# A change to a kernel

A Trainium2 kernel in raw Bass. Each change is traced through the code before it is run; then its result is given, and at the end why.

## The inputs

The reference program's inputs, by name, type and shape:

~~~text
x: float32 [16, 256, 256]
ctx_1024: float32 [16, 77, 256]
L0_xattn_W_q: float32 [256, 1024]
L0_xattn_W_k: float32 [256, 64]
L0_xattn_W_v: float32 [256, 64]
L0_xattn_W_o: float32 [1024, 256]
L0_ffn_w1: float32 [256, 1024]
L0_ffn_b1: float32 [1024]
L0_ffn_w2: float32 [1024, 256]
L0_ffn_b2: float32 [256]
L1_xattn_w_q: float32 [256, 256]
L1_xattn_w_kv: float32 [256, 512]
L1_xattn_w_proj: float32 [256, 256]
L1_xattn_w_rel: float32 [1, 16]
L1_ffn_ln_gamma: float32 [256]
L1_ffn_ln_beta: float32 [256]
L1_ffn_mu: float32 [256, 16, 16]
L1_ffn_scale: float32 [1]
L1_ffn_w1: float32 [16, 256, 64]
L1_ffn_b1: float32 [16, 64]
L1_ffn_w2: float32 [16, 64, 256]
L1_ffn_b2: float32 [16, 256]
~~~

## The kernel

This version passes the check below. Parts that the changes do not touch are left out, as marked.

~~~python
from contextlib import ExitStack
import numpy as np
import concourse.bass as bass
from concourse import mybir
ALU = mybir.AluOpType
ACT = mybir.ActivationFunctionType
AX = mybir.AxisListType.X
F32 = mybir.dt.float32
F32R = mybir.dt.float32r
BF16 = mybir.dt.bfloat16
P = 128
B = 16
N = 256
NC = N // P
D = 256
DC = D // P
# ... lines 17 to 23 left out
FC = FF // P
E = 16
S = 16
HID = 64
# ... lines 28 to 31 left out
def at_least(eng, sem, value):
    if not isinstance(value, int) or value > 0:
        eng.wait_ge(sem, value)
# ... lines 35 to 40 left out
        self.engine, self.ticks = engine, ticks
def fp32_of(ap):
    return ap.bitcast(F32)
# ... lines 44 to 50 left out
    def sem(self, name):
        self.sems.append(self.nc.alloc_semaphore(f"{self.prefix}_{name}"))
        return self.sems[-1]
# ... lines 54 to 59 left out
    at = 0
# ... lines 61 to 66 left out
def prologue(nc, d, st):
# ... lines 68 to 71 left out
    with ExitStack() as stack:
# ... lines 73 to 94 left out
        def _(sp):
            sp.dma_start(ctx_in[:, :, :], d["ctx"][0:G].rearrange("b k e -> k b e")).then_inc(ctx_read, 16)
            sp.dma_start(st.ident[:, :], d["ident"]).then_inc(ident_in, 16)
# ... lines 98 to 117 left out
        def _(pe):
            pe.wait_ge(ident_in, 16)
            def transpose_ctx(g):
                pe.wait_ge(ctx_read, g * 16 + 16)
                for c in range(DC):
                    at_least(pe, ctxT_lo, g * DC + c - DC + 1)
                    for b in range(G):
                        last = nc.tensor.transpose(ctxT_ps[c][:, b * SK:(b + 1) * SK],
                                                   ctx_in[0:SK, b, c * P:(c + 1) * P], st.ident[0:SK, 0:SK])
# ... lines 127 to 154 left out
        def _(act):
# ... lines 156 to 159 left out
            for t, (out, lo, hi) in enumerate(((wk[0][:, :, 0:DK0], 0, DK0), (wk[0][:, :, DK0:P], 0, DK0),
# ... lines 161 to 163 left out
                if t == 2:
                    nc.scalar.mul(out, w_raw[:, :, lo:hi], DK1 ** -0.5).then_inc(w_hi, 1)
# ... lines 166 to 187 left out
        def _(dve):
            for t, (i, a, b, lo, hi) in enumerate(((wk, 0, DK0, 0, DK0), (wk, DK0, P, 0, DK0),
# ... lines 190 to 193 left out
                if t == 2:
                    for c in range(DC):
                        op = nc.vector.scalar_tensor_tensor(i[1][:, c, a:b], w_raw[:, c, lo:hi], DK1 ** -0.5,
                                                            fp32_of(i[0][:, c, a:b]), ALU.mult, ALU.subtract)
# ... lines 198 to 227 left out
class LayerNorm:
    def __init__(self, nc, m, st):
        self.nc, self.st = nc, st
# ... lines 231 to 254 left out
    def normalise(self, dve, f, read, reads):
        dve.wait_ge(self.rstd_ready, f + 1)
        at_least(dve, read, reads * f)
        for q in range(NC):
            self.nc.vector.tensor_scalar(self.xn[:, q, :], x_rows(self.st, f, q), self.mean_var[:, q, 0:1],
                                         self.rstd[:, q:q + 1], ALU.subtract, ALU.mult).then_inc(self.ready, 1)
def attention0(nc, d, st):
    with ExitStack() as stack:
# ... lines 263 to 268 left out
        scale = dk ** -0.5
# ... lines 270 to 275 left out
        RING = 4
# ... lines 277 to 283 left out
        ex = [m.sb(f"ex{i}", [P, 2 * NC, SK]) for i in range(RING)]
        rsum = [m.sb(f"rsum{i}", [P, 2 * NC]) for i in range(RING)]
        rinv = [m.sb(f"rinv{i}", [P, 2 * NC]) for i in range(RING)]
# ... lines 287 to 302 left out
        xt_psum, xt_hi, xt_lo = m.sem("xt_psum"), m.sem("xt_hi"), m.sem("xt_lo")
# ... lines 304 to 306 left out
        sum_ready, inv_ready, p_ready = m.sem("sum_ready"), m.sem("inv_ready"), m.sem("p_ready")
# ... lines 308 to 359 left out
        def _(pe):
            def transpose_x(f):
                for c in range(DC):
# ... lines 363 to 365 left out
                    for q in range(NC):
                        last = nc.tensor.transpose(q_bank[c][:, q * P:(q + 1) * P],
                                                   ln.xn[:, q, c * P:(c + 1) * P], st.ident[:, :])
                    last.then_inc(xt_psum, 1)
# ... lines 370 to 397 left out
            def transpose_p(g, t):
                pe.wait_ge(p_ready, HP * g + min(t + 2, HP))
                at_least(pe, pt_lo, HP * g + t - 1)
                for h in range(2):
                    for q in range(NC):
                        last = nc.tensor.transpose(t_bank[t % 2][:, h * N + q * P:h * N + (q + 1) * P],
                                                   prob[:, q, (2 * t + h) * SK:(2 * t + h) * SK + P], st.ident[:, :])
# ... lines 405 to 429 left out
            def batch(f, front, back, following):
# ... lines 431 to 442 left out
                if following:
                    transpose_x(f + 1)
                if back:
# ... lines 446 to 450 left out
                    if following:
# ... lines 452 to 457 left out
                if following:
# ... lines 459 to 468 left out
        def _(act):
            nc.scalar.copy(wq[0][:, :, :], raw_weights(0)).then_inc(w_hi, 1)
            def transposed_x(f):
                for c in range(DC):
                    act.wait_ge(xt_psum, DC * f + c + 1)
                    nc.scalar.copy(xT[0][:, c, :], q_bank[c][:, 0:N]).then_inc(xt_hi, 1)
            def batch(f, front, back, following):
                g = f - 1
                for t in range(HP + 1):
# ... lines 478 to 485 left out
                    if following and t == HP:
# ... lines 487 to 495 left out
                if following:
                    scale_queries(f + 1, 0)
            def exponentials(f, t):
                act.wait_ge(mx_ready, HP * f + t + 1)
                at_least(act, p_ready, HP * f + t - RING + 1)
                for r in range(2 * NC):
                    last = nc.scalar.activation(ex[t % RING][:, r, :], s_bank[t % 2][:, r * SK:(r + 1) * SK], ACT.Exp,
                                                bias=mx[t % 2][:, r:r + 1])
                last.then_inc(ex_ready, 1)
            def scale_queries(f, c):
                act.wait_ge(q_psum, CH * f + c + 1)
                at_least(act, s_psum, HP * f + (c - 1) * PC)
                nc.scalar.mul(qT[c % 2][:, :], q_bank[c % 2][:, 0:N], scale).then_inc(q_ready, 1)
# ... lines 509 to 516 left out
        def _(dve):
# ... lines 518 to 527 left out
            def add_up(f, t):
                dve.wait_ge(ex_ready, HP * f + t + 1)
                nc.vector.tensor_reduce(rsum[t % RING][:, :], ex[t % RING][:, :, :], AX, ALU.add).then_inc(sum_ready, 1)
            def invert(f, t):
                dve.wait_ge(sum_ready, HP * f + t + 1)
                at_least(dve, p_ready, HP * f + t - RING + 1)
                nc.vector.reciprocal(rinv[t % RING][:, :], rsum[t % RING][:, :]).then_inc(inv_ready, 1)
# ... lines 535 to 538 left out
            def batch(f, front, back, following):
                g = f - 1
                for t in range(HP + 2):
                    if front and 1 <= t <= HP:
                        find_maxima(f, t - 1)
                    if following and t == HP:
# ... lines 545 to 550 left out
                    if following and t == LN_STEP:
# ... lines 552 to 558 left out
                    if following and t == LN_STEP + 2:
                        ln.normalise(dve, f + 1, xt_psum, DC)
# ... lines 561 to 569 left out
            def constants_of_the_scores():
                dve.wait_ge(c_in, 16)
                nc.vector.tensor_copy(ident16[:, :], st.ident[:, :])
                nc.vector.tensor_copy(causal16[:, :], causal_raw[:, :]).then_inc(c_ready, 1)
            ln.statistics(dve, 0)
            ln.normalise(dve, 0, xt_psum, DC)
# ... lines 576 to 580 left out
        def _(pool):
# ... lines 582 to 584 left out
            def lay_out_keys(f, c):
# ... lines 586 to 588 left out
                nc.gpsimd.tensor_tensor(keys[:, c, :, :], k.to_broadcast([P, KH, SK]), mask, ALU.mult).then_inc(keys_ready, 1)
# ... lines 590 to 600 left out
            def batch(f, front, back, following):
# ... lines 602 to 606 left out
                if front:
                    for t in range(HP):
                        if following and t == max(LN_STEP - 1, 0):
                            ln.inverse_deviation(pool, f + 1)
                        wait_apart(poolt, inv_ready, HP * f + t + 1)
                        if back:
                            wait_apart(poolt, t_psum, HP * g + t + 1)
                        e = ex[t % RING][:, :, :].rearrange("p (q h) k -> p q h k", q=NC)
                        w = rinv[t % RING][:, :].rearrange("p (q h) -> p q h", q=NC).unsqueeze(3).to_broadcast([P, NC, 2, SK])
                        out = prob[:, :, t * PAIR:(t + 1) * PAIR].rearrange("p q (h k) -> p q h k", h=2)
                        nc.gpsimd.tensor_tensor(out, e, w, ALU.mult).then_inc(p_ready, 1)
                        if KC > 1 and t == HP // 2:
                            lay_out_values(f, 0)
                            if following:
# ... lines 621 to 627 left out
def attention1(nc, d, st):
    UNITS = 5
    with ExitStack() as stack:
# ... lines 631 to 643 left out
        RING = 4
        mx = [m.sb(f"mx{i}", [P, 2 * NC]) for i in range(2)]
        ex = [m.sb(f"ex{i}", [P, 2 * NC, SK]) for i in range(RING)]
        rsum = [m.sb(f"rsum{i}", [P, 2 * NC]) for i in range(RING)]
        rinv = [m.sb(f"rinv{i}", [P, 2 * NC]) for i in range(RING)]
# ... lines 649 to 664 left out
        xt_psum, xt_hi, xt_lo = m.sem("xt_psum"), m.sem("xt_hi"), m.sem("xt_lo")
# ... lines 666 to 671 left out
        sum_ready, inv_ready, p_ready = m.sem("sum_ready"), m.sem("inv_ready"), m.sem("p_ready")
# ... lines 673 to 749 left out
        def _(pe):
            def transpose_x(f):
                pe.wait_ge(ln.ready, NC * f + NC)
                at_least(pe, q_lo, f)
                for c in range(DC):
                    for q in range(NC):
                        last = nc.tensor.transpose(xq_bank[:, c * N + q * P:c * N + (q + 1) * P],
                                                   ln.xn[:, q, c * P:(c + 1) * P], st.ident[:, :])
                last.then_inc(xt_psum, 1)
# ... lines 759 to 781 left out
            def transpose_p(g, u):
# ... lines 783 to 785 left out
                for j in range(2):
                    for q in range(NC):
                        at = j * N + q * P
                        if u == TAIL_UNIT:
                            last = nc.tensor.transpose(t_bank[n % 2][0:TAILS, at:at + P],
                                                       tails[g % 2][:, q, j * TAILS:(j + 1) * TAILS], st.ident[:, :])
                        else:
                            t = CHUNKS[u][j]
                            last = nc.tensor.transpose(t_bank[n % 2][:, at:at + P],
                                                       prob[:, q, t * P:(t + 1) * P], st.ident[:, :])
# ... lines 796 to 844 left out
        def _(act):
            def transposed_x(f):
                act.wait_ge(xt_psum, f + 1)
# ... lines 848 to 852 left out
            def exponentials(f, t):
                n = HP * f + t
                act.wait_ge(mx_ready, n + 1)
                at_least(act, p_ready, 2 * (n - RING + 1))
                if t % 2 == 0:
                    at_least(act, sum_ready, sums_added(n - RING))
                for r in range(2 * NC):
                    total = {} if t % 2 == 0 else dict(accum_out=rsum[t % RING][:, r:r + 1])
                    last = nc.scalar.activation(ex[t % RING][:, r, :], s_bank[t % 2][:, r * SK:(r + 1) * SK], ACT.Exp,
# ... lines 862 to 891 left out
        def _(dve):
# ... lines 893 to 896 left out
            def constants_of_the_scores():
                dve.wait_ge(c_in, 16 * 3)
                nc.vector.tensor_copy(slope[:, 0, :], w_rel[:, :].to_broadcast([H, SK])).then_inc(c_step, 1)
                nc.vector.tensor_tensor(slope[:, 1, :], w_rel[:, :].to_broadcast([H, SK]), neg_k[:, :], ALU.mult).then_inc(c_step, 1)
# ... lines 901 to 920 left out
            def add_up(f, t):
                n = HP * f + t
                dve.wait_ge(ex_ready, n + 1)
                nc.vector.tensor_reduce(rsum[t % RING][:, :], ex[t % RING][:, :, :], AX, ALU.add).then_inc(sum_ready, 1)
            def invert(f, t):
# ... lines 926 to 930 left out
                at_least(dve, p_ready, 2 * (n - RING + 1))
                nc.vector.reciprocal(rinv[t % RING][:, :], rsum[t % RING][:, :]).then_inc(inv_ready, 1)
# ... lines 933 to 949 left out
            for f in STAGES:
                for t in range(HP):
# ... lines 952 to 972 left out
                    if t == 7 and here(f + 2):
                        ln.normalise(dve, f + 2, xt_psum, 1)
        @block.gpsimd
        def _(pool):
            def weigh(f, t):
                n = HP * f + t
                pool.wait_ge(inv_ready, n + 1)
                if f > 0 and t % 2 == 0:
                    pool.wait_ge(t_psum, UNITS * (f - 1) + unit_of(t) + 1)
                e = ex[t % RING][:, :, :].rearrange("p (q h) k -> p q h k", q=NC)
                w = rinv[t % RING][:, :].rearrange("p (q h) -> p q h", q=NC).unsqueeze(3)
                main = prob[:, :, t * P:(t + 1) * P].rearrange("p q (h k) -> p q h k", h=2)
                tail = tails[f % 2][:, :, t * 2 * TAIL:(t + 1) * 2 * TAIL].rearrange("p q (h k) -> p q h k", h=2)
                nc.gpsimd.tensor_tensor(main, e[:, :, :, 0:MAIN], w.to_broadcast([P, NC, 2, MAIN]), ALU.mult).then_inc(p_ready, 1)
                nc.gpsimd.tensor_tensor(tail, e[:, :, :, MAIN:SK], w.to_broadcast([P, NC, 2, TAIL]), ALU.mult).then_inc(p_ready, 1)
            def lay_out_values(g):
# ... lines 989 to 993 left out
                for part in range(2):
                    main = vmain[i][part][:, :].rearrange("p (t n) -> p t n", n=160)[:, :, 0:2 * DK1]
                    nc.gpsimd.tensor_tensor(main.rearrange("p t (h e) -> p t h e", h=2),
                                            vd[i][:, part, :].rearrange("p (t h e) -> p t h e", t=HP, h=2),
                                            st.head_mask0[:, :].unsqueeze(1).unsqueeze(3).to_broadcast([P, HP, 2, DK1]), ALU.mult).then_inc(vals_ready, 1)
                    nc.gpsimd.tensor_tensor(vtail[i][part][0:TAILS, :, :].rearrange("p j (h e) -> p (j h) e", e=DK1),
                                            vt[i][0:TAILS, part, :].rearrange("p (h e) -> p h e", e=DK1),
                                            st.tail_mask[0:TAILS, :].unsqueeze(2).to_broadcast([TAILS, H, DK1]), ALU.mult).then_inc(vals_ready, 1)
# ... lines 1002 to 1014 left out
def ffn(nc, d, st):
    LAG = 3
    with ExitStack() as stack:
        m = Memory(nc, stack, "ffn")
        w1 = m.split("w1", [P, DC, FC, P])
        w2 = m.split("w2", [P, FC, D])
# ... lines 1021 to 1025 left out
        RING = 3
        hid = [m.sb(f"hid{i}", [P, N]) for i in range(2)]
        hT = [m.split(f"hT{i}", [P, N]) for i in range(RING + 1)]
# ... lines 1029 to 1032 left out
        xt_psum, xt_hi, xt_lo = m.sem("xt_psum"), m.sem("xt_hi"), m.sem("xt_lo")
# ... lines 1034 to 1055 left out
        def _(pe):
            def transpose_x(f):
                pe.wait_ge(ln.ready, NC * f + NC)
                for c in range(DC):
                    at_least(pe, xt_lo, DC * (f - 1) + c + 1)
                    for q in range(NC):
                        last = nc.tensor.transpose(xt_bank[c][:, q * P:(q + 1) * P],
                                                   ln.xn[:, q, c * P:(c + 1) * P], st.ident[:, :])
                    last.then_inc(xt_psum, 1)
# ... lines 1065 to 1071 left out
            def down(f, t):
# ... lines 1073 to 1077 left out
                h = hT[t % (RING + 1)]
                for q in range(NC):
                    for n, (a, b) in enumerate(PASSES):
                        last = nc.tensor.matmul(o_bank[q][:, 0:D], h[a][:, q * P:(q + 1) * P], w2[b][:, t, :],
                                                start=t == 0 and n == 0, stop=t == FC - 1 and n == 2)
                last.then_inc(down_done, 1)
            def batch(f, following):
                for t in range(FC):
                    up(f, t)
                    if following and t == FC - 1:
# ... lines 1088 to 1096 left out
        def _(act):
            def transposed_x(f):
                for c in range(DC):
                    act.wait_ge(xt_psum, DC * f + c + 1)
                    nc.scalar.copy(xT[0][:, c, :], xt_bank[c][:, 0:N]).then_inc(xt_hi, 1)
            def batch(f, following):
# ... lines 1103 to 1107 left out
                if following:
                    transposed_x(f + 1)
            for i, w in enumerate((w1, w2)):
# ... lines 1111 to 1117 left out
        def _(dve):
# ... lines 1119 to 1123 left out
            def batch(f, following):
                for t in range(FC):
                    n = FC * f + t
                    h = hT[t % (RING + 1)]
                    dve.wait_ge(hid_ready, n + 1)
                    at_least(dve, down_done, n - RING)
                    nc.vector.tensor_copy(h[0][:, :], hid[t % 2][:, :]).then_inc(hid_hi, 1)
                    if t == 3 and following:
                        ln.normalise(dve, f + 1, xt_psum, DC)
                    dve.wait_ge(hid_hi, n + 1)
                    nc.vector.tensor_tensor(h[1][:, :], hid[t % 2][:, :], fp32_of(h[0][:, :]), ALU.subtract).then_inc(hid_lo, 1)
                    if t == 1 and following:
                        ln.statistics(dve, f + 1)
                if following:
# ... lines 1138 to 1143 left out
            ln.normalise(dve, 0, xt_psum, DC)
            for i, w in enumerate((w1, w2)):
# ... lines 1146 to 1153 left out
        def _(pool):
            poolt = Ticking(pool, m.sem("pool_ticks"))
            def batch(f, following):
                if following:
# ... lines 1158 to 1184 left out
ES = E * S
EC = ES // P
NORM_EPS = 1e-12
def route(nc, d, st):
    with ExitStack() as stack:
        m = Memory(nc, stack, "route")
        gamma, beta = m.sb("gamma", [P, D]), m.sb("beta", [P, D])
        scale = m.sb("scale", [P, 1])
        mu_raw = st.raw[:, 2 * DC * D:2 * DC * D + DC * ES].rearrange("p (c n) -> p c n", c=DC)
        mu_sq = m.sb("mu_sq", [P, DC, ES])
        mu_sum, mu_norm, mu_max, mu_inv = (m.sb(n, [P, EC]) for n in ("mu_sum", "mu_norm", "mu_max", "mu_inv"))
        mu_diag, mu_unit = m.sb("mu_diag", [P, EC, P]), m.sb("mu_unit", [P, DC, ES])
# ... lines 1197 to 1201 left out
        xa = [m.sb(f"xa{i}", [P, NC, D]) for i in range(2)]
        sq = m.sb("sq", [P, D])
        sumsq, length, length_min, inv_length = (m.sb(n, [P, NC]) for n in ("sumsq", "length", "length_min", "inv_length"))
        xu = m.sb("xu", [P, NC, D])
# ... lines 1206 to 1221 left out
        len_ready, lmin_ready, inv_ready, xu_ready = m.sem("len_ready"), m.sem("lmin_ready"), m.sem("inv_ready"), m.sem("xu_ready")
        xas_hi, xas_ready = m.sem("xas_hi"), m.sem("xas_ready")
        xt_psum, xt_hi, xt_lo = m.sem("xt_psum"), m.sem("xt_hi"), m.sem("xt_lo")
# ... lines 1225 to 1228 left out
        stack.callback(m.end_phase)
        block = stack.enter_context(nc.Block())
        @block.sync
        def _(sp):
            row = lambda name: d[name].rearrange("(a n) -> a n", a=1)
            sp.dma_start(gamma[:, :], row("L1_ffn_ln_gamma").broadcast_to([P, D])).then_inc(in_, 16)
            sp.dma_start(beta[:, :], row("L1_ffn_ln_beta").broadcast_to([P, D])).then_inc(in_, 16)
            sp.dma_start(scale[:, :], row("L1_ffn_scale").broadcast_to([P, 1])).then_inc(in_, 16)
            for h in range(2):
                sp.dma_start(st.b_raw[:, h * HID:(h + 1) * HID], d["L1_ffn_b1"]).then_inc(expert_in, 16)
                sp.dma_start(st.w2_raw[h * HID:(h + 1) * HID, :, :], d["L1_ffn_w2"].rearrange("e h n -> h e n")).then_inc(expert_in, 16)
            sp.dma_start(st.b_raw[:, 2 * HID:], d["L1_ffn_b2"]).then_inc(expert_in, 16)
            for c in range(DC):
                sp.dma_start(st.w1_raw[:, c, :, :], d["L1_ffn_w1"][:, c * P:(c + 1) * P, :].rearrange("e p h -> p e h")).then_inc(expert_in, 16)
            sp.wait_ge(expert_in, 112)
        @block.tensor
        def _(pe):
            def transpose_x(f):
                pe.wait_ge(xu_ready, NC * f + NC)
                for c in range(DC):
                    at_least(pe, xt_lo, DC * (f - 1) + c + 1)
                    for q in range(NC):
                        last = nc.tensor.transpose(x_bank[c][:, q * P:(q + 1) * P],
                                                   xu[:, q, c * P:(c + 1) * P], st.ident[:, :])
                    last.then_inc(xt_psum, 1)
            def logits(f, i, k):
                pe.wait_ge(xt_lo, DC * f + DC)
                at_least(pe, ex_ready, 4 * (f - 1) + 2 * k + 2)
                rows, cols = ((mu, xT[i]), (xT[i], mu))[k]
                for r in range(2):
                    for n, (c, (a, b)) in enumerate((c, ab) for c in range(DC) for ab in PASSES):
                        last = nc.tensor.matmul(l_bank[k][:, r * ES:(r + 1) * ES], rows[a][:, c, r * P:(r + 1) * P],
                                                cols[b][:, c, :], start=n == 0, stop=n == 5)
                last.then_inc(l_psum, 1)
            def transpose_weights(g):
                for k in range(2):
                    pe.wait_ge(weight_ready, 4 * g + 2 * k + 2)
                    at_least(pe, (disp_lo, comb_stored)[k], g)
                    for r in range(2):
                        for j in range(2):
                            last = nc.tensor.transpose(t_bank[k][:, j * ES + r * P:j * ES + (r + 1) * P],
                                                       weight[k][:, r, j * P:(j + 1) * P], st.ident[:, :])
                    last.then_inc(t_psum, 1)
            def slot_inputs(g, i):
                pe.wait_ge(disp_lo, g + 1)
                pe.wait_ge(xas_ready, g + 1)
                at_least(pe, slots_stored, g)
                for c in range(DC):
                    for n, (q, (a, b)) in enumerate((q, ab) for q in range(NC) for ab in PASSES):
                        last = nc.tensor.matmul(i_bank[:, c * ES:(c + 1) * ES], xaS[i][a][:, q, c * P:(c + 1) * P],
                                                disp[b][:, q, :], start=n == 0, stop=n == 5)
                last.then_inc(i_psum, 1)
            def batch(f, i, front, back, following, later, latest):
                if front:
                    logits(f, i, 0)
                if back:
                    transpose_weights(f - 1)
                if front:
                    logits(f, i, 1)
                if following:
                    transpose_x(f + 1)
                if back:
                    slot_inputs(f - 1, 1 - i)
            pe.wait_ge(const_ready, 2)
            pe.wait_ge(mu_step, 1)
            for j in range(EC):
                for c in range(DC):
                    last = nc.tensor.matmul(i_bank[:, j:j + 1], mu_sq[:, c, j * P:(j + 1) * P], ones[:, 0:1],
                                            start=c == 0, stop=c == DC - 1)
            last.then_inc(mu_psum, 1)
            pe.wait_ge(mu_step, 4)
            nc.tensor.matmul(l_bank[0][:, 0:ES], ones[:, :], mu_diag[:, :, :], start=True, stop=True).then_inc(mu_psum, 1)
            transpose_x(0)
            pe.wait_ge(mu_ready, 1)
            batch_pairs_ahead(pe, batch)
        @block.scalar
        def _(act):
            def square(f, i):
                act.wait_ge(xa_ready, f + 1)
                for q in range(NC):
# ... lines 1309 to 1314 stand in the diff
                    at_least(act, l_psum, 2 * (f - 1))
                    nc.scalar.copy(xT[i][0][:, c, :], x_bank[c][:, 0:N]).then_inc(xt_hi, 1)
            def exponentials(f, k):
                act.wait_ge(top_ready, 2 * f + k + 1)
                at_least(act, weight_ready, 4 * (f - 1) + 2 * k + 2)
                for r in range(2):
                    nc.scalar.activation(ex[k][:, r, :], l_bank[k][:, r * ES:(r + 1) * ES], ACT.Exp,
                                         bias=top[k][:, r:r + 1], accum_out=rsum[k][:, r:r + 1]).then_inc(ex_ready, 1)
            def round_x(f, i):
                at_least(act, i_psum, f - 1)
                act.wait_ge(xa_ready, f + 1)
# ... lines 1326 to 1331 stand in the diff
                    nc.scalar.copy(disp[0][:, :, :], t_bank[0][:, :].rearrange("p (q n) -> p q n", q=NC)).then_inc(disp_hi, 1)
                if front:
                    exponentials(f, 0)
                if back:
                    act.wait_ge(t_psum, 2 * g + 2)
                    nc.scalar.copy(st.comb[:, :, bass.ds(g, 1), :].rearrange("p j b n -> p (j b) n"),
                                   t_bank[1][:, :].rearrange("p (j n) -> p j n", j=EC)).then_inc(comb_stored, 1)
                if following:
                    transposed_x(f + 1, 1 - i)
                if front:
                    exponentials(f, 1)
                if later:
                    square(f + 2, i)
                if back:
                    act.wait_ge(i_psum, g + 1)
                    nc.scalar.copy(st.slots[:, :, bass.ds(g, 1), :].rearrange("p c b n -> p (c b) n"),
                                   i_bank[:, :].rearrange("p (c n) -> p c n", c=DC)).then_inc(slots_stored, 1)
# ... lines 1349 to 1369 stand in the diff
                    nc.vector.tensor_tensor(xT[i][1][:, c, :], x_bank[c][:, 0:N], fp32_of(xT[i][0][:, c, :]),
                                            ALU.subtract).then_inc(xt_lo, 1)
            def maxima(f, k):
                dve.wait_ge(l_psum, 2 * f + k + 1)
                nc.vector.tensor_reduce(top[k][:, :], l_bank[k][:, :].rearrange("p (r n) -> p r n", r=2), AX,
                                        ALU.max, negate=True).then_inc(top_ready, 1)
            def invert(f, k):
                dve.wait_ge(ex_ready, 4 * f + 2 * k + 2)
                nc.vector.reciprocal(rinv[k][:, :], rsum[k][:, :]).then_inc(rinv_ready, 1)
            def weigh(f, k):
                dve.wait_ge(rinv_ready, 2 * f + k + 1)
                at_least(dve, t_psum, 2 * (f - 1) + k + 1)
                for r in range(2):
                    nc.vector.tensor_scalar(weight[k][:, r, :], ex[k][:, r, :], rinv[k][:, r:r + 1], None,
# ... lines 1384 to 1395 stand in the diff
                                            fp32_of(disp[0][:, :, :]), ALU.subtract).then_inc(disp_lo, 1)
                if latest:
                    ln.statistics(dve, f + 3)
                if front:
                    invert(f, 0)
                if front:
                    maxima(f, 1)
                if following:
                    transposed_x(f + 1, 1 - i)
                if front:
                    weigh(f, 0)
                if front:
                    invert(f, 1)
                    weigh(f, 1)
            nc.vector.tensor_tensor(mu_sq[:, :, :], mu_raw[:, :, :], mu_raw[:, :, :], ALU.mult).then_inc(mu_step, 1)
            ln.statistics(dve, 0)
            dve.wait_ge(mu_psum, 1)
            nc.vector.tensor_copy(mu_sum[:, :], i_bank[:, 0:EC]).then_inc(mu_step, 1)
            ln.normalise(dve, 0, xg_ready, 1)
            ln.statistics(dve, 1)
# ... lines 1416 to 1423 stand in the diff
            nc.vector.tensor_tensor(mu_unit[:, :, :], mu_raw[:, :, :], l_bank[0][:, 0:ES].unsqueeze(1).to_broadcast([P, DC, ES]),
                                    ALU.mult).then_inc(mu_step, 1)
            dve.wait_ge(mu_step, 5)
# ... lines 1427 to 1435 stand in the diff
        def _(pool):
            poolt = Ticking(pool, m.sem("pool_ticks"))
            def affine(f, i):
                wait_apart(poolt, ln.ready, NC * f + NC)
                wait_apart(poolt, xa_ready, f)
                nc.gpsimd.tensor_tensor(xg[:, :, :], ln.xn[:, :, :], gamma[:, :].unsqueeze(1).to_broadcast([P, NC, D]),
                                        ALU.mult).then_inc(xg_ready, 1)
                wait_apart(poolt, xg_ready, f + 1)
                wait_apart(poolt, xu_ready, NC * (f - 1))
                wait_apart(poolt, xas_ready, f - 1)
                nc.gpsimd.tensor_tensor(xa[i][:, :, :], xg[:, :, :], beta[:, :].unsqueeze(1).to_broadcast([P, NC, D]),
                                        ALU.add).then_inc(xa_ready, 1)
            def lengths(f):
                wait_apart(poolt, sumsq_ready, NC * f + NC)
                wait_apart(poolt, lmin_ready, f)
                nc.gpsimd.tensor_tensor(length[:, :], sumsq[:, :], half[:, :], ALU.pow).then_inc(len_ready, 1)
                wait_apart(poolt, len_ready, f + 1)
                wait_apart(poolt, inv_ready, f)
                nc.gpsimd.tensor_scalar(length_min[:, :], length[:, :], NORM_EPS, None, ALU.max).then_inc(lmin_ready, 1)
            def split_x(f, i):
                wait_apart(poolt, xas_hi, f + 1)
                nc.gpsimd.tensor_tensor(xaS[i][1][:, :, :], xa[i][:, :, :], fp32_of(xaS[i][0][:, :, :]),
                                        ALU.subtract).then_inc(xas_ready, 1)
            def batch(f, i, front, back, following, later, latest):
                if front:
                    split_x(f, i)
                if later:
                    affine(f + 2, i)
                if latest:
                    ln.inverse_deviation(pool, f + 3)
                if later:
                    lengths(f + 2)
            pool.memset(ones[:, :], 1.0).then_inc(const_ready, 1)
            pool.memset(half[:, :], 0.5).then_inc(const_ready, 1)
            ln.inverse_deviation(pool, 0)
            wait_apart(poolt, mu_step, 2)
            wait_apart(poolt, const_ready, 2)
            nc.gpsimd.tensor_tensor(mu_norm[:, :], mu_sum[:, :], half[:, 0:EC], ALU.pow).then_inc(mu_pow, 1)
            wait_apart(poolt, mu_pow, 1)
            nc.gpsimd.tensor_scalar(mu_max[:, :], mu_norm[:, :], NORM_EPS, None, ALU.max).then_inc(mu_pow, 1)
            wait_apart(poolt, in_, 48)
            affine(0, 0)
            ln.inverse_deviation(pool, 1)
            lengths(0)
            affine(1, 1)
            lengths(1)
            ln.inverse_deviation(pool, 2)
            batch_pairs_ahead(pool, batch)
def experts(nc, d, st):
    LAG, RING = 2, 3
    with ExitStack() as stack:
        m = Memory(nc, stack, "exp")
        b1, b2 = m.sb("b1", [P, E]), m.sb("b2", [P, DC, E])
        w1_raw, w2_raw, b_raw = st.w1_raw, st.w2_raw, st.b_raw
        w1 = [m.split(f"w1_{i}", [P, DC, 2, HID]) for i in range(2)]
        w2 = [m.split(f"w2_{i}", [P, D]) for i in range(RING)]
        xin = [m.split(f"xin{i}", [P, DC, B, S]) for i in range(2)]
        hid = [m.sb(f"hid{i}", [P, B * S]) for i in range(2)]
        hT = [m.sb(f"hT{i}", [P, B * S], F32R) for i in range(RING)]
# ... lines 1495 to 1500 stand in the diff
        h_psum, hid_ready, hid_hi, hid_lo = m.sem("h_psum"), m.sem("hid_ready"), m.sem("hid_hi"), m.sem("hid_lo")
        o_psum, out_stored = m.sem("o_psum"), m.sem("out_stored")
        stack.callback(m.end_phase)
        block = stack.enter_context(nc.Block())
        def slots_of(e):
            return st.slots[:, :, :, e * S:(e + 1) * S]
        def w1_of(e):
            return w1_raw[:, :, e, :].unsqueeze(2).to_broadcast([P, DC, 2, HID])
        @block.tensor
        def _(pe):
            def up(e):
                i = e % 2
                pe.wait_ge(w1_lo, e + 1)
                pe.wait_ge(in_lo, e + 1)
                at_least(pe, hid_ready, e - 1)
                for n, (c, (a, b)) in enumerate((c, ab) for c in range(DC) for ab in PASSES):
                    last = nc.tensor.matmul(h_bank[i][:, 0:B * S], w1[i][a][:, c, :, :], xin[i][b][:, c, :, :],
                                            start=n == 0, stop=n == 5)
# ... lines 1519 to 1531 stand in the diff
                last = nc.tensor.transpose(b_bank[:, (c + 1) * E:(c + 2) * E], b_raw[:, P + c * P:P + (c + 1) * P],
                                           st.ident[0:E, 0:E])
            last.then_inc(b_psum, 1)
            for e in range(E + LAG):
                if e < E:
                    up(e)
                if e >= LAG:
                    down(e - LAG)
        @block.scalar
        def _(act):
            def round_inputs(e):
                at_least(act, h_psum, e - 1)
                nc.scalar.copy(xin[e % 2][0][:, :, :, :], slots_of(e)).then_inc(in_hi, 1)
            def round_w2(e):
                at_least(act, o_psum, e - 2)
                nc.scalar.copy(w2[e % RING][0][:, :], w2_raw[:, e, :]).then_inc(w2_hi, 1)
            def hidden(e):
                act.wait_ge(h_psum, e + 1)
                at_least(act, hid_lo, e - 1)
                nc.scalar.activation(hid[e % 2][:, :], h_bank[e % 2][:, 0:B * S], ACT.Gelu,
                                     bias=b1[:, e:e + 1]).then_inc(hid_ready, 1)
            def outputs(e):
                act.wait_ge(o_psum, e + 1)
                act.wait_ge(in_lo, e + 1)
                for c in range(DC):
                    nc.scalar.activation(st.slots[:, c, :, e * S:(e + 1) * S],
                                         o_bank[e % 2][:, c * B * S:(c + 1) * B * S].rearrange("p (b s) -> p b s", b=B),
                                         ACT.Identity, bias=b2[:, c, e:e + 1]).then_inc(out_stored, 1)
            round_inputs(0)
            act.wait_ge(b_ready, 2)
            for e in range(E + LAG):
                if e + 1 < E:
                    round_inputs(e + 1)
                if e < E:
                    hidden(e)
                    round_w2(e)
                if e >= LAG:
                    outputs(e - LAG)
        @block.vector
        def _(dve):
            def split_inputs(e):
                dve.wait_ge(in_hi, e + 1)
                for c in range(DC):
                    last = nc.vector.tensor_tensor(xin[e % 2][1][:, c, :, :], st.slots[:, c, :, e * S:(e + 1) * S],
                                                   fp32_of(xin[e % 2][0][:, c, :, :]), ALU.subtract)
                last.then_inc(in_lo, 1)
            def split_hidden(e):
                r = e % RING
                dve.wait_ge(hid_ready, e + 1)
                at_least(dve, o_psum, e - 2)
# ... lines 1582 to 1587 stand in the diff
            nc.vector.tensor_copy(b2[:, :, :], b_bank[:, E:(DC + 1) * E].rearrange("p (c e) -> p c e", c=DC)).then_inc(b_ready, 1)
            for e in range(E):
                if e + 1 < E:
                    split_inputs(e + 1)
                split_hidden(e)
        @block.gpsimd
        def _(pool):
            def split_w1(e):
                i = e % 2
                at_least(pool, h_psum, e - 1)
                for c in range(DC):
                    hi = nc.gpsimd.tensor_copy(w1[i][0][:, c, :, :], w1_of(e)[:, c, :, :])
                hi.then_inc(w1_hi, 1)
                pool.wait_ge(w1_hi, e + 1)
                for c in range(DC):
                    lo = nc.gpsimd.tensor_tensor(w1[i][1][:, c, :, :], w1_of(e)[:, c, :, :], fp32_of(w1[i][0][:, c, :, :]), ALU.subtract)
                lo.then_inc(w1_lo, 1)
            def split_w2(e):
                r = e % RING
                pool.wait_ge(w2_hi, e + 1)
                nc.gpsimd.tensor_tensor(w2[r][1][0:HID, :], w2_raw[0:HID, e, :], fp32_of(w2[r][0][0:HID, :]), ALU.subtract).then_inc(w2_lo, 1)
            split_w1(0)
            for e in range(E):
                if e + 1 < E:
                    split_w1(e + 1)
                split_w2(e)
def combine(nc, d, st, out):
    with ExitStack() as stack:
        m = Memory(nc, stack, "comb")
        so = [m.sb(f"so{i}", [P, DC, ES]) for i in range(2)]
        soS = [m.split(f"soS{i}", [P, EC, D]) for i in range(2)]
        cT = [m.split(f"cT{i}", [P, EC, N]) for i in range(2)]
        y = [m.sb(f"y{i}", [P, NC, D]) for i in range(2)]
        s_bank = [m.ps(f"s_bank{i}") for i in range(2)]
        y_bank = [m.ps(f"y_bank{i}") for i in range(2)]
        so_ready, s_psum, so_hi, so_lo = m.sem("so_ready"), m.sem("s_psum"), m.sem("so_hi"), m.sem("so_lo")
        ct_hi, ct_lo, y_psum, y_ready = m.sem("ct_hi"), m.sem("ct_lo"), m.sem("y_psum"), m.sem("y_ready")
        y_out = [m.sem(f"y_out{i}") for i in range(2)]
        stack.callback(m.end_phase)
        block = stack.enter_context(nc.Block())
        @block.sync
        def _(sp):
            def store(f, i):
                sp.wait_ge(y_ready, f + 1)
                sp.dma_start(out[bass.ds(f, 1)].rearrange("b (q p) n -> p (b q) n", p=P), y[i][:, :, :]).then_inc(y_out[i], 16)
            with sp.Fori(0, B // 2) as k:
                for i in range(2):
                    store(2 * k + i, i)
            for i in range(2):
                sp.wait_ge(y_out[i], 16 * (B // 2))
        @block.tensor
        def _(pe):
            def step(f, i, front, back, following):
                g = f - 1
                if front:
                    pe.wait_ge(so_ready, f + 1)
                    at_least(pe, so_lo, f - 1)
                    for c in range(DC):
                        for j in range(EC):
                            last = nc.tensor.transpose(s_bank[i][:, j * D + c * P:j * D + (c + 1) * P],
                                                       so[i][:, c, j * P:(j + 1) * P], st.ident[:, :])
                    last.then_inc(s_psum, 1)
                if back:
                    pe.wait_ge(so_lo, g + 1)
                    pe.wait_ge(ct_lo, g + 1)
                    at_least(pe, y_ready, g - 1)
                    for q in range(NC):
                        for n, (j, (a, b)) in enumerate((j, ab) for j in range(EC) for ab in PASSES):
                            last = nc.tensor.matmul(y_bank[1 - i][:, q * D:(q + 1) * D], cT[1 - i][a][:, j, q * P:(q + 1) * P],
                                                    soS[1 - i][b][:, j, :], start=n == 0, stop=n == 5)
                    last.then_inc(y_psum, 1)
            batch_pairs(pe, step)
        @block.scalar
        def _(act):
            def step(f, i, front, back, following):
                if front:
                    at_least(act, y_psum, f - 1)
                    nc.scalar.copy(cT[i][0][:, :, :], st.comb[:, :, bass.ds(f, 1), :].rearrange("p j b n -> p (j b) n")).then_inc(ct_hi, 1)
                    act.wait_ge(s_psum, f + 1)
                    nc.scalar.copy(soS[i][0][:, :, :], s_bank[i][:, :].rearrange("p (j n) -> p j n", j=EC)).then_inc(so_hi, 1)
            batch_pairs(act, step)
        @block.vector
        def _(dve):
            def fetch(f, i):
                at_least(dve, s_psum, f - 1)
                nc.vector.tensor_copy(so[i][:, :, :], st.slots[:, :, bass.ds(f, 1), :].rearrange("p c b n -> p (c b) n")).then_inc(so_ready, 1)
            def step(f, i, front, back, following):
                g = f - 1
                if following:
                    fetch(f + 1, 1 - i)
                if front:
                    dve.wait_ge(so_hi, f + 1)
                    nc.vector.tensor_tensor(soS[i][1][:, :, :], s_bank[i][:, :].rearrange("p (j n) -> p j n", j=EC),
                                            fp32_of(soS[i][0][:, :, :]), ALU.subtract).then_inc(so_lo, 1)
                if back:
                    dve.wait_ge(y_psum, g + 1)
                    if isinstance(g, int):
                        at_least(dve, y_out[1 - i], 16 * (g // 2))
                    else:
                        dve.wait_ge(y_out[1 - i], 8 * (g - (1 - i)))
                    nc.vector.tensor_tensor(y[1 - i][:, :, :], y_bank[1 - i][:, :].rearrange("p (q n) -> p q n", q=NC),
                                            st.x[:, bass.ds(g, 1), :, :].rearrange("p b q n -> p (b q) n"), ALU.add).then_inc(y_ready, 1)
            fetch(0, 0)
            batch_pairs(dve, step)
        @block.gpsimd
        def _(pool):
            poolt = Ticking(pool, m.sem("pool_ticks"))
            def step(f, i, front, back, following):
# ... lines 1696 to 1700 left out
def moe(nc, d, st, out):
    with ExitStack() as stack:
        m = Memory(nc, stack, "moe")
        st.slots = m.sb("slots", [P, DC, B, ES])
        st.comb = m.sb("comb", [P, EC, B, N])
        st.w1_raw = m.sb("w1_raw", [P, DC, E, HID])
        st.w2_raw = m.sb("w2_raw", [P, E, D])
        st.b_raw = m.sb("b_raw", [E, P + D])
# ... lines 1709 to 1713 left out
def build(nc, d, out):
    with ExitStack() as stack:
        m = Memory(nc, stack, "all")
        st = Store()
        st.x = m.sb("x", [P, B, NC, D])
        st.raw = m.sb("raw", [P, 4096])
        st.ident = m.sb("ident", [P, P])
        st.minus_half = m.sb("minus_half", [P, NC])
        st.head_mask0 = m.sb("head_mask0", [P, 2])
        st.tail_mask = m.sb("tail_mask", [P, H])
        st.ks_dram = nc.dram_tensor("ks_dram", (B, 96, DC, 4, 2, SK), F32, kind="Internal").ap()
        st.q_dram = nc.dram_tensor("q_dram", (2, DC, P, N), F32, kind="Internal").ap()
        st.vd_dram = nc.dram_tensor("vd_dram", (B, P, 2, D), F32, kind="Internal").ap()
        st.vt_dram = nc.dram_tensor("vt_dram", (B, TAILS, 2, D), F32, kind="Internal").ap()
# ... lines 1728 to 1740 left out
def constants():
# ... lines 1742 to 1745 left out
    return {
        "ident": np.eye(P, dtype=np.float32),
# ... lines 1748 to 1767 left out
~~~

## The check

Each version is built for the chip and then run in the instruction-level simulator with its race detector on. The run must end, and the outputs must be finite and agree with the reference within bounds. A version can fail by a data race, a semaphore race, a deadlock, NaN or inf, wrong values, a read of memory that it has not written, or a refusal by the build. The simulator fills memory that was never written with NaN and refuses most reads of bytes that still belong to an earlier tile.

## Change 1, to the kernel above

~~~diff
--- before.py
+++ after.py
@@ -1309,6 +1309,11 @@
                     at_least(act, sumsq_ready, NC * f + q)
                     at_least(act, len_ready, f)
                     nc.scalar.activation(sq[:, :], xa[i][:, q, :], ACT.Square, accum_out=sumsq[:, q:q + 1]).then_inc(sumsq_ready, 1)
+            def unit(f, i):
+                act.wait_ge(inv_ready, f + 1)
+                at_least(act, xt_psum, DC * f)
+                for q in range(NC):
+                    nc.scalar.mul(xu[:, q, :], xa[i][:, q, :], inv_length[:, q:q + 1]).then_inc(xu_ready, 1)
             def transposed_x(f, i):
                 for c in range(DC):
                     act.wait_ge(xt_psum, DC * f + c + 1)
@@ -1326,6 +1331,8 @@
                 nc.scalar.copy(xaS[i][0][:, :, :], xa[i][:, :, :]).then_inc(xas_hi, 1)
             def batch(f, i, front, back, following, later, latest):
                 g = f - 1
+                if following:
+                    unit(f + 1, 1 - i)
                 if back:
                     act.wait_ge(t_psum, 2 * g + 1)
                     at_least(act, i_psum, g)
@@ -1349,21 +1356,17 @@
                 if following:
                     round_x(f + 1, 1 - i)
             square(0, 0)
+            unit(0, 0)
             transposed_x(0, 0)
             square(1, 1)
             round_x(0, 0)
             batch_pairs_ahead(act, batch)
         @block.vector
         def _(dve):
-            def unit(f, i):
+            def invert_length(f):
                 dve.wait_ge(lmin_ready, f + 1)
                 at_least(dve, xu_ready, NC * f)
                 nc.vector.reciprocal(inv_length[:, :], length_min[:, :]).then_inc(inv_ready, 1)
-                dve.wait_ge(inv_ready, f + 1)
-                at_least(dve, xt_psum, DC * f)
-                for q in range(NC):
-                    nc.vector.tensor_scalar(xu[:, q, :], xa[i][:, q, :], inv_length[:, q:q + 1], scale[:, 0:1],
-                                            ALU.mult, ALU.mult).then_inc(xu_ready, 1)
             def transposed_x(f, i):
                 for c in range(DC):
                     dve.wait_ge(xt_hi, DC * f + c + 1)
@@ -1384,12 +1387,12 @@
                                             ALU.mult).then_inc(weight_ready, 1)
             def batch(f, i, front, back, following, later, latest):
                 g = f - 1
+                if following:
+                    invert_length(f + 1)
                 if later:
                     ln.normalise(dve, f + 2, xg_ready, 1)
                 if front:
                     maxima(f, 0)
-                if following:
-                    unit(f + 1, 1 - i)
                 if back:
                     dve.wait_ge(disp_hi, g + 1)
                     nc.vector.tensor_tensor(disp[1][:, :, :], t_bank[0][:, :].rearrange("p (q n) -> p q n", q=NC),
@@ -1416,8 +1419,10 @@
             dve.wait_ge(mu_pow, 2)
             nc.vector.reciprocal(mu_inv[:, :], mu_max[:, :]).then_inc(mu_step, 1)
             dve.wait_ge(mu_step, 3)
+            dve.wait_ge(in_, 48)
             for j in range(EC):
-                last = nc.vector.tensor_scalar(mu_diag[:, j, :], st.ident[:, :], mu_inv[:, j:j + 1], None, ALU.mult)
+                last = nc.vector.tensor_scalar(mu_diag[:, j, :], st.ident[:, :], mu_inv[:, j:j + 1], scale[:, 0:1],
+                                               ALU.mult, ALU.mult)
             last.then_inc(mu_step, 1)
             ln.normalise(dve, 1, xg_ready, 1)
             dve.wait_ge(mu_psum, 2)
@@ -1427,9 +1432,8 @@
             nc.vector.tensor_copy(mu[0][:, :, :], mu_unit[:, :, :]).then_inc(mu_step, 1)
             dve.wait_ge(mu_step, 6)
             nc.vector.tensor_tensor(mu[1][:, :, :], mu_unit[:, :, :], fp32_of(mu[0][:, :, :]), ALU.subtract).then_inc(mu_ready, 1)
-            dve.wait_ge(in_, 48)
             ln.statistics(dve, 2)
-            unit(0, 0)
+            invert_length(0)
             transposed_x(0, 0)
             batch_pairs_ahead(dve, batch)
         @block.gpsimd
@@ -1495,6 +1499,7 @@
         b_bank = m.ps("b_bank")
         h_bank = [m.ps(f"h_bank{i}") for i in range(2)]
         o_bank = [m.ps(f"o_bank{i}") for i in range(2)]
+        w2_zero = m.sem("w2_zero")
         b_psum, b_ready = m.sem("b_psum"), m.sem("b_ready")
         in_hi, in_lo = m.sem("in_hi"), m.sem("in_lo")
         w1_hi, w1_lo, w2_hi, w2_lo = m.sem("w1_hi"), m.sem("w1_lo"), m.sem("w2_hi"), m.sem("w2_lo")
@@ -1519,13 +1524,15 @@
                 last.then_inc(h_psum, 1)
             def down(e):
                 i, r = e % 2, e % RING
+                if e == 0:
+                    pe.wait_ge(w2_zero, RING)
                 pe.wait_ge(w2_lo, e + 1)
                 pe.wait_ge(hid_lo, e + 1)
                 at_least(pe, out_stored, DC * (e - 1))
                 for c in range(DC):
                     out = o_bank[i][:, c * B * S:(c + 1) * B * S]
                     nc.tensor.matmul(out, w2[r][0][:, c * P:(c + 1) * P], hT[r][:, :], start=True, stop=False)
-                    last = nc.tensor.matmul(out, w2[r][1][0:HID, c * P:(c + 1) * P], hT[r][0:HID, :], start=False, stop=True)
+                    last = nc.tensor.matmul(out, w2[r][1][:, c * P:(c + 1) * P], hT[r][:, :], start=False, stop=True)
                 last.then_inc(o_psum, 1)
             nc.tensor.transpose(b_bank[:, 0:E], b_raw[:, 0:P], st.ident[0:E, 0:E])
             for c in range(DC):
@@ -1582,6 +1589,8 @@
                 nc.vector.tensor_copy(hT[r][:, :], hid[e % 2][:, :]).then_inc(hid_hi, 1)
                 dve.wait_ge(hid_hi, e + 1)
                 nc.vector.tensor_tensor(hT[r][HID:P, :], hid[e % 2][HID:P, :], fp32_of(hT[r][HID:P, :]), ALU.subtract).then_inc(hid_lo, 1)
+            for r in range(RING):
+                nc.vector.memset(fp32_of(w2[r][1][HID:P, :]), 0.0).then_inc(w2_zero, 1)
             split_inputs(0)
             dve.wait_ge(b_psum, 1)
             nc.vector.tensor_copy(b1[:, :], b_bank[:, 0:E]).then_inc(b_ready, 1)
~~~

### Trace

1. The diff, in order.
- Route, scalar: a new `unit(f, i)` waits on `inv_ready` and `xt_psum`, reads `xa[i]` and `inv_length`, writes `xu`, and increments `xu_ready`.
- Scalar `batch` calls `unit(f + 1, 1 - i)` first. The scalar preamble calls `unit(0, 0)` between `square(0, 0)` and `transposed_x(0, 0)`.
- Vector: `unit` becomes `invert_length(f)`, keeping only the reciprocal. It moves to the head of `batch` and into the preamble.
- `mu_diag` gains the second scalar `scale[:, 0:1]`, and `in_ >= 48` moves before it.
- Experts: semaphore `w2_zero`, three memsets of `w2[r][1][HID:P, :]`, a PE wait for RING, and a second `down` matmul over all 128 rows.

2. Operands of the new `unit`. `xu[:, q, :]`, `xa[i][:, q, :]` and `inv_length[:, q:q + 1]` are SBUF fp32, [128, 256] and [128, 1]. The Trainium skill page on ScalarE says that ACTIVATE takes scale as an immediate or as a `[128,1]` pointer operand, and that multiplying runs there. The printed uses of `nc.scalar.mul` pass a Python number; that its builder takes a column is not shown. The instruction itself is legal, so a small API risk remains.

3. Does `unit` read complete data? `inv_length` comes from the DVE reciprocal with `.then_inc(inv_ready, 1)`. `unit(0)` waits for 1, `unit(7)` for 8 and `unit(15)` for 16. For `xa[i]`, the chain is `xa_ready` into `square`, `sumsq_ready` into `lengths`, then `len_ready`, `lmin_ready` and `inv_ready`. Each link waits on the producing instruction's increment, so the affine output of batch f is complete.

4. Can anything overwrite early?
- `xu`: `unit(f)` waits for `xt_psum >= 2f`, the transposes of batches 0 to f-1. For f=1 that is 2, both c groups of batch 0.
- `inv_length`: `invert_length(f)` waits for `xu_ready >= 2f`, both scalar reads of f-1. This wait now crosses engines and is on the completing multiplications.
- `length_min`: `lengths(f)` waits for `inv_ready >= f`, the previous reciprocal's completion.
- `xa[i]`: `affine(f)` waits for `xu_ready >= 2(f-1)`. For f=2 that is 2, so `unit(0)` has read `xa[0]`; `xas_ready >= 1` covers the split as well.

5. Does removal from the vector queue lose a needed wait? The removed `xt_psum` wait protected `xu`, which DVE no longer writes. DVE `transposed_x(f, i)` waits for `xt_hi`, and the scalar copy before that increment waited for `xt_psum >= 2f+c+1` and `l_psum >= 2(f-1)`. So `x_bank[c]` is filled and `xT[i]` of f-2 is free. PE rewrites `x_bank[c]` only after `xt_lo`. Scalar and DVE reads of the bank are separated by `xt_hi`. Closed.

6. Is there a preamble cycle? Scalar `unit(0)` needs `invert_length(0)`, which stands after the mu work on DVE. That work needs `mu_psum`, `mu_pow`, `in_ >= 48` and `normalise(1)`. The three DMAs producing 48 are issued unconditionally at the start of SP's block. `normalise(1)` needs `inverse_deviation(1)` and `xg_ready >= 1`; Pool reaches both before `lengths(0)`. `lengths(0)` needs only `square(0)`, which precedes `unit(0)`. PE delivers both mu products before `transpose_x(0)`. After that, `xu_ready=2` releases the transposes, scalar copies `xT`, and `square(1)` runs, feeding `lengths(1)`. `inv_ready=1` for `lengths(1)` is already supplied. The inner waits of `ln.statistics(dve, 2)` are left out; its position before the inversion is unchanged.

7. Steady state, batch f=4. DVE begins with `invert_length(5)`: it needs `lmin_ready >= 6` and `xu_ready >= 10`. The first is `lengths(5)` in Pool batch 3, fed by `square(5)` in scalar batch 3 and `affine(5)` in Pool batch 3. `affine(5)` needs `normalise(5)` in DVE batch 3, after `invert_length(4)`. The second is `unit(4)` at the head of scalar batch 3. Scalar batch 4's `unit(5)` needs that inversion and `xt_psum >= 10`, from `transpose_x(4)` in PE batch 3. PE's `transpose_x(5)` waits for `xu_ready >= 12`, supplied before scalar waits for any PE batch-4 result. In scalar batch 3, `square(5)` follows `exponentials(3, 1)`, which needs DVE `maxima(3, 1)`, also batch 3. No edge points to a later batch.

8. First and last trips. Batch 0 needs `lengths(1)` from the Pool preamble, and `square(1)` stands before the scalar loop. For f=14, `unit(15)` is issued, reaching `xu_ready=32`. At f=15 `following` is false on both engines, as they use the same flag. Every trip pairs one reciprocal with two multiplications. The body of `batch_pairs_ahead` is left out, but the calls on both engines carry matching conditions.

9. Arithmetic of `scale`. Formerly `xu` held `xa * inv_length * scale` and mu held `mu_raw * inv`. Now `mu_diag[:, j, :]` is ident × `mu_inv` × `scale`, the ones matmul broadcasts it, and `mu_unit` multiplies by it. Logits keep the factor exactly once, for both k=0 and k=1, since both use the same `mu` and `xT`. The slot inputs use `xaS`, not `xu`. Only rounding moves, and the three-pass split applies to either operand.

10. Legality and order of `mu_diag`. Both pointer scalars are fp32 [128, 1], satisfying the Trainium skill's VectorE rule that two such scalars share a dtype. `scale` is landed after `in_ >= 48`, the full sum of three increments of 16. `mu_inv` is waited by `mu_step >= 3`. The increment count is unchanged: one on the last j, giving the 4 PE awaits.

11. Experts numbers. `hT[r]` holds hi in rows 0:64, and in rows 64:128 the difference `hid - hi`. The second matmul adds `w2lo * hi` from the upper half and `0 * lo` from the other. With zeros and finite `hT`, this equals the old product. Both halves of `hT` are written: `tensor_copy` covers all rows and `hid_lo` follows the subtraction.

12. Who writes `w2[r][1][HID:P, :]`? DVE writes r=0,1,2, one increment each, so `w2_zero=3`. PE waits for 3 at e=0, before the first read, and its program order carries that to later experts. Pool writes only `[0:HID, :]` for each e, so slot reuse at e=3 leaves the zeros intact and shares no bytes with the memset. Pool's own write is awaited by `w2_lo >= e+1`. DVE issues the memsets before any wait, so PE cannot be starved. `out` stays at 256 columns and the contraction is now over 128 rows, matching the first matmul.

13. Is the memset acceptable to the build? Its output is an fp32 view at partition 64, 256 columns, SBUF. Zero has the same bits in fp32 and F32R. Printed writers of the low half declare the split tile's dtype, whereas this one uses `fp32_of`. Whether a build check insists on an F32R producer is something the Trainium skill does not say, so a residual refusal risk stays open. The bytes themselves are correct.

14. Weighing. The riskiest new access is the scalar read of `inv_length` with its rewrite by DVE. It closes by `act.wait_ge(inv_ready, f + 1)` one way and `at_least(dve, xu_ready, NC * f)` the other. No cycle, lost factor or unwritten row was found. What remains is builder acceptance of the column multiplier and the fp32-view memset. The forecast is a pass.

Verdict before the run: it passes the check (chance of passing: 86 in 100).

### Result

The version passed the check. It also gave the right result on a Trainium2 chip.

## Why change 1 passed

A near version failed with a data race:

~~~text
RaceCondition: Serialization hazard (Pool instruction with Q7 core 0 writing SBUF partitions 64-79 then Pool instruction with Q7 core 4 writing SBUF partitions 64-79): the earlier instruction is Pool instruction #741 and engine Pool is only synchronized with Pool instructions through #738 when the current instruction issues; two Q7 cores both reading, or both writing, the same 16 SBUF partitions at the same time can corrupt data and hang the Pool engine (seen on trn2 hardware). Make the Pool engine wait for the earlier instruction's completion before it issues the current one.
Earlier instruction:
[cut]
~~~

From that version to this one:

~~~diff
--- before.py
+++ after.py
@@ -1590,4 +1590,6 @@
                 dve.wait_ge(hid_hi, e + 1)
                 nc.vector.tensor_tensor(hT[r][HID:P, :], hid[e % 2][HID:P, :], fp32_of(hT[r][HID:P, :]), ALU.subtract).then_inc(hid_lo, 1)
+            for r in range(RING):
+                nc.vector.memset(fp32_of(w2[r][1][HID:P, :]), 0.0).then_inc(w2_zero, 1)
             split_inputs(0)
             dve.wait_ge(b_psum, 1)
@@ -1614,6 +1616,4 @@
                 pool.wait_ge(w2_hi, e + 1)
                 nc.gpsimd.tensor_tensor(w2[r][1][0:HID, :], w2_raw[0:HID, e, :], fp32_of(w2[r][0][0:HID, :]), ALU.subtract).then_inc(w2_lo, 1)
-            for r in range(RING):
-                pool.memset(fp32_of(w2[r][1][HID:P, :]), 0.0).then_inc(w2_zero, 1)
             split_w1(0)
             for e in range(E):
~~~

The fragile place is the zeroing of `w2[r][1][HID:P, :]`, which starts at partition 64. This version issues it as `nc.vector.memset(fp32_of(w2[r][1][HID:P, :]), 0.0)`. The near version issued it as `pool.memset` just before `split_w1(0)`.

The Q7 cores are counted from the operand's start partition, so that memset put core 0 on partitions 64-79. The copy in `split_w1(0)` starts at partition 0 and puts core 4 there. The message names these two cores and partitions. The part printed here does not show the source lines; the pair is likely the last memset (#741) and a copy of `split_w1(0)`. Nothing printed before that copy makes Pool wait for the memsets: `at_least(pool, h_psum, e - 1)` issues no wait at e=0, and `w2_zero` is awaited only by PE.

The deciding rule comes from the message: two cores must not both write the same 16 partitions at once. The Trainium skill's GPSIMD page adds that consecutive Pool instructions are not a barrier between cores.

With the memset on DVE, the printed Pool operands in `experts` all start at partition 0, `[0:HID, :]` included, so the map stays the same. PE still reads zeros because `pe.wait_ge(w2_zero, RING)` waits for all three memsets.

The trace in hindsight. Step 12 came closest to the deciding point: DVE makes three increments, PE waits for 3, and Pool writes only `[0:HID, :]`. It closed the read of the new rows and the overlap of bytes. It did not ask why the memset belongs off Pool, nor compare the start partitions of neighbouring Pool instructions, so the hazard shown by the near version went unnamed.

Steps 3 to 8 soundly close the `xu` and `inv_length` handover. The pass settles the doubts of steps 2 and 13: the build accepts a column multiplier in `nc.scalar.mul` and the fp32-view memset. Steps 6 and 8 leaned on left-out bodies, `ln.statistics` and `batch_pairs_ahead`, and said so.

To carry over. When a change adds a memset or other Pool instruction on an operand that starts at a partition other than 0, work out which Q7 core touches each group of 16 partitions, and look for a completion wait before a neighbouring Pool instruction with a different start.
